# GroupNorm plus 8-head attention block in raw Bass: the start-up semaphore credits on GpSimd and their effect on the PE32/PLO and maxima pipelines

A Trainium2 kernel in raw Bass, reviewed for correctness before it was run.

## The reference

~~~python
import numpy as np
import jax
import jax.numpy as jnp
def _softmax(x, axis=-1):
    return jax.nn.softmax(x, axis=axis)
def _gelu(x):
    return jax.nn.gelu(x, approximate=True)
def _silu(x):
    return jax.nn.silu(x)
def _sigmoid(x):
    return jax.nn.sigmoid(x)
def _layernorm(x, axis=-1, eps=1e-5):
    m = jnp.mean(x, axis=axis, keepdims=True)
    v = jnp.var(x, axis=axis, keepdims=True)
    return (x - m) / jnp.sqrt(v + eps)
def _scatter_add(tgt, idx, src, axis=0):
    return tgt.at[idx].add(src)
def _segment_sum(src, seg, n):
    return jax.ops.segment_sum(src, seg, n)
kernel_name = 'mk_conv_preact_d1_conv_nchw512_015b0d'
def setup_inputs(seed: int = 0):
    np.random.seed(seed)
    _w = jnp.asarray
    def _rec_inputs():
        import jax
        import jax.numpy as jnp
        _gk = jax.random.key(seed)
        x = -0.0001732 + 1 * jax.random.normal(jax.random.fold_in(_gk, 1), (4, 512, 48, 48), jnp.float32)
        return x
    x = _rec_inputs()
    def _L0_conv_setup():
        import jax, jax.numpy as jnp
        import numpy as np
        HEADS = 8
        key = jax.random.key(seed)
        ks = jax.random.split(key, 6)
        b, c, w, h = (4, 512, 48, 48)
        qc, vc = (512, 512)
        s = 1.0 / np.sqrt(c)
        return {'x': jax.random.normal(ks[0], (b, c, w, h), dtype=jnp.float32), 'Wq': jax.random.normal(ks[1], (qc, c), dtype=jnp.float32) * s, 'Wk': jax.random.normal(ks[2], (qc, c), dtype=jnp.float32) * s, 'Wv': jax.random.normal(ks[3], (vc, c), dtype=jnp.float32) * s, 'Wsc': jax.random.normal(ks[4], (vc, c), dtype=jnp.float32) * s, 'gamma': jax.random.normal(ks[5], (1, vc, 1, 1), dtype=jnp.float32)}
    _L0_conv_all = _L0_conv_setup()
    _L0_conv_in = {k: v for k, v in _L0_conv_all.items() if k in ('Wq', 'Wk', 'Wv', 'Wsc', 'gamma', )}
    del _L0_conv_all
    return {
        "x": x,
        "L0_conv_Wq": _L0_conv_in["Wq"],
        "L0_conv_Wk": _L0_conv_in["Wk"],
        "L0_conv_Wv": _L0_conv_in["Wv"],
        "L0_conv_Wsc": _L0_conv_in["Wsc"],
        "L0_conv_gamma": _L0_conv_in["gamma"],
    }
def reference(x, L0_conv_Wq, L0_conv_Wk, L0_conv_Wv, L0_conv_Wsc, L0_conv_gamma):
    import jax
    import jax.numpy as jnp
    def _L0_conv_ref(x, Wq, Wk, Wv, Wsc, gamma):
        import jax, jax.numpy as jnp
        import numpy as np
        HEADS = 8
        b, c, w, h = x.shape
        n = w * h
        dq = Wq.shape[0] // HEADS
        dv = Wv.shape[0] // HEADS
        q = jnp.einsum('bchw,oc->bohw', x, Wq).reshape(b, HEADS, dq, n)
        k = jnp.einsum('bchw,oc->bohw', x, Wk).reshape(b, HEADS, dq, n)
        v = jnp.einsum('bchw,oc->bohw', x, Wv).reshape(b, HEADS, dv, n)
        attn = jax.nn.softmax(jnp.einsum('bhdn,bhdm->bhnm', q, k), axis=-1)
        out = jnp.einsum('bhnm,bhdm->bnhd', attn, v)
        out = out.reshape(b, w, h, HEADS * dv).transpose(0, 3, 1, 2)
        sc = jnp.einsum('bchw,oc->bohw', x, Wsc)
        return gamma * out + sc
    def _gn(v, G=32, eps=1e-5):
        B_, C_, H_, W_ = v.shape
        g = v.reshape(B_, G, C_ // G, H_, W_)
        m = jnp.mean(g, axis=(2, 3, 4), keepdims=True)
        s = jnp.var(g, axis=(2, 3, 4), keepdims=True)
        return ((g - m) / jnp.sqrt(s + eps)).reshape(v.shape)
    def _ln_c(v, eps=1e-6):
        m = jnp.mean(v, axis=1, keepdims=True)
        s = jnp.var(v, axis=1, keepdims=True)
        return (v - m) / jnp.sqrt(s + eps)
    def _ln_t(v, eps=1e-5):
        m = jnp.mean(v, axis=-1, keepdims=True)
        s = jnp.var(v, axis=-1, keepdims=True)
        return (v - m) / jnp.sqrt(s + eps)
    def _to_tokens(v):
        B_, C_, H_, W_ = v.shape
        return v.reshape(B_, C_, H_ * W_).transpose(0, 2, 1)
    def _from_tokens(t, like):
        B_, C_, H_, W_ = like.shape
        return t.transpose(0, 2, 1).reshape(B_, C_, H_, W_)
    x = x + _L0_conv_ref(_gn(x), L0_conv_Wq, L0_conv_Wk, L0_conv_Wv, L0_conv_Wsc, L0_conv_gamma)
    return x
_drawn_inputs = setup_inputs
def setup_inputs(seed=0):
    import zlib
    import numpy as np
    out = dict(_drawn_inputs(seed))
    spreads = {}
    factors = {}
    for name, (base, spread) in spreads.items():
        noise = np.random.default_rng([zlib.crc32(name.encode()), seed]).standard_normal(out[name].shape)
        drawn = base * np.exp(spread * noise) if base else spread * noise
        out[name] = jnp.asarray(drawn.astype(out[name].dtype))
    for name, factor in factors.items():
        out[name] = (out[name] * factor).astype(out[name].dtype)
    return out
~~~

## The kernel before

This version failed with a data race:

~~~text
RaceCondition: Single-core race (core 0)
WRITE(PLO) without proper synchronization with prior op WRITE(PLO) which is Pool instruction #13, but this WRITE is only synchronized with Pool instructions through #11.
Prior Instruction I-17152 :  PL Memset out=[dt.float16@PLO_set:[[2304, 128], [1, 2]]] mode=Const constant=0  update:S[s_pfree]+=3
Current Instruction I-17153 :  PL Memset out=[dt.float16@PLO_set:[[2304, 128], [1, 2]]] mode=Const constant=0  update:S[s_mxf]+=2
~~~

~~~python
from contextlib import ExitStack
import concourse.bass as bass
from concourse import mybir
F32 = mybir.dt.float32
F16 = mybir.dt.float16
BF16 = mybir.dt.bfloat16
ALU = mybir.AluOpType
ACT = mybir.ActivationFunctionType
AX = mybir.AxisListType
P = 128
BATCH, C, N = 4, 512, 48 * 48
HEADS = 8
D = C // HEADS
CT = C // P
BLOCKS = HEADS // 2
CH = 384
NCH = N // CH
QT = CH // P
MT = N // P
V1 = 2 * D + 1
OW = V1 + 1
PB = 3
PAIR = 2 * CH
PARTS = N // PAIR
GROUP = C // 32
EPS = 1e-5
WS = 64.0
QS = 8.0
ONE = 256.0
SS = QS * QS
UNITS = NCH * MT
U_W, U_GN, U_SC, U_V, U_QK, U_SHIFT, U_FIN = 4 * CT, 2, CT * 3, MT, NCH, 1, 3
def build(nc, x, wq, wk, wv, wsc, gamma, out):
    ctx = ExitStack()
    with ctx:
        def sb(name, shape, dt):
            return ctx.enter_context(nc.sbuf_tensor(name, shape, dt))
        def sem(name):
            return ctx.enter_context(nc.semaphore(name))
        QH = sb("QH", [P, 2, 2, N], F16)
        KH = sb("KH", [P, 2, 2, N], F16)
        QB = sb("QB", [P, 2, 2, N], F16)
        KB = sb("KB", [P, 2, 2, N], F16)
        V = sb("V", [P, MT, HEADS * V1], F16)
        xh = sb("xh", [P, CT, N], F16)
        xl = sb("xl", [P, CT, N], F16)
        WT = sb("WT", [P, 4, 2, CT, C], F16)
        PE32 = sb("PE32", [P, PB, PAIR], F32)
        PLO = sb("PLO", [P, PB, PAIR], F16)
        xr = sb("xr", [P, N], F32)
        attn = sb("attn", [P, N], F32)
        Oe = sb("Oe", [P, 2, QT, V1], F32)
        gam = sb("gam", [P, C], F32)
        identf = sb("identf", [P, P], F32)
        identh = sb("identh", [P, P], F16)
        gmat = sb("gmat", [P, P], F32)
        mx3 = sb("mx3", [P, 2, MT * PARTS], F32)
        cmx = sb("cmx", [P, 2 * MT], F32)
        cneg = sb("cneg", [P, 2 * MT], F32)
        c16 = sb("c16", [P, 4 * MT], F16)
        cT = sb("cT", [4 * MT, P], F16)
        rc = sb("rc", [P, 2, QT, 1], F32)
        stat = sb("stat", [P, CT, NCH, 6], F32)
        mv = sb("mv", [P, CT, 2], F32)
        gn = sb("gn", [P, 10, CT], F32)
        gn_mean, gn_dev, gn_sq, gn_var, gn_ve, gn_root, gn_r, gn_a, gn_b, gn_rstd = (
            gn[:, i, :] for i in range(10))
        SL = [ctx.enter_context(nc.psum_tensor(f"SL{i}", [P, 2, 512], F32)) for i in range(2)]
        MX = ctx.enter_context(nc.psum_tensor("MX", [P, 2, 512], F32))
        OB = ctx.enter_context(nc.psum_tensor("OB", [P, 2, 512], F32))
        stage = PE32[:, :, :].rearrange("p a n -> p (a n)")[:, 0:2 * PAIR].bitcast(F16).rearrange(
            "p (s a n) -> p s a n", s=2, a=4)
        wnat = [t[:, :, :].rearrange("p t n -> p (t n)").bitcast(F32) for t in (xh, xl)]
        xrc = xr[:, :].rearrange("p (s n) -> p s n", s=3)
        s_const = sem("s_const")
        s_wld = sem("s_wld")
        s_gam = sem("s_gam")
        s_d = sem("s_d")
        s_hi = sem("s_hi")
        s_dfree = sem("s_dfree")
        s_score = sem("s_score")
        s_exp = sem("s_exp")
        s_rest = sem("s_rest")
        s_restp = sem("s_restp")
        s_pfree = sem("s_pfree")
        s_mx = sem("s_mx")
        s_mxf = sem("s_mxf")
        s_oe = sem("s_oe")
        s_rc = sem("s_rc")
        s_pool = sem("s_pool")
        s_post = sem("s_post")
        s_cc = sem("s_cc")
        s_ct = sem("s_ct")
        s_crow = sem("s_crow")
        s_pack = [sem(f"s_pack{i}") for i in range(2)]
        s_qk = sem("s_qk")
        s_gx = [sem(f"s_gx{i}") for i in range(2)]
        s_gd = sem("s_gd")
        s_gt = sem("s_gt")
        s_gh = sem("s_gh")
        s_gv = sem("s_gv")
        s_mark = sem("s_mark")
        s_phase = sem("s_phase")
        s_gn0 = sem("s_gn0")
        s_gn = sem("s_gn")
        s_gs = sem("s_gs")
        s_ld = [sem(f"s_ld{i}") for i in range(3)]
        s_add = sem("s_add")
        s_st = [sem(f"s_st{i}") for i in range(3)]
        block = ctx.enter_context(nc.Block())
        class At:
            def __init__(self):
                self.d = self.hi = self.blk = self.gn = self.ring = self.qk = self.mxblk = 0
            def goto_body(self, b):
                self.d = self.d + b * (U_GN + U_SC + U_V + BLOCKS * (U_QK + U_SHIFT + U_FIN))
                self.hi = self.hi + b * (U_V + BLOCKS * U_QK)
                self.blk = self.blk + b * BLOCKS
                self.gn = self.gn + b
                self.ring = self.ring + b * (BLOCKS + 4)
                self.qk = self.qk + b * BLOCKS
                self.mxblk = self.mxblk + b * BLOCKS
                return self
        def program(eng, do):
            at = At()
            do.weights(at)
            do.norm(at, 0)
            do.shortcut(at, 0)
            do.values(at)
            do.qk(at, 0)
            do.maxima(at)
            do.shift(at, 0)
            do.qk(at, 1)
            def body(b, at, last):
                for j in range(BLOCKS):
                    following = not last or j + 1 < BLOCKS
                    do.attend(at, b, j, following)
                    if following:
                        do.shift(at, (j + 1) % 2)
                    do.finish(at, b, j)
                    if j == BLOCKS - 2 and not last:
                        do.norm(at, b + 1)
                        do.shortcut(at, b + 1)
                    if j == BLOCKS - 1 and not last:
                        do.values(at)
                    if not last or j + 2 < BLOCKS:
                        do.qk(at, (j + 2) % BLOCKS)
            def placed(b):
                a = At()
                a.__dict__.update(at.__dict__)
                return a.goto_body(b)
            with eng.Fori(0, BATCH - 1) as b:
                body(b, placed(b), False)
            body(BATCH - 1, placed(BATCH - 1), True)
        def attend_chunks(eng, chunk):
            chunk(0, True)
            with eng.Fori(1, NCH) as c:
                chunk(c, False)
        def exps_before(at):
            return at.blk * UNITS
        @block.sync
        def _(sp):
            class Do:
                def weights(self, at):
                    for i, w in enumerate((wq, wk, wv, wsc)):
                        dst = wnat[i // 2][:, (i % 2) * CT * C:(i % 2 + 1) * CT * C]
                        sp.dma_start(dst.rearrange("p (t c) -> p t c", t=CT),
                                     w.rearrange("(t p) c -> p t c", p=P)).then_inc(s_wld, 16)
                    sp.dma_start(gam[:, :], gamma.partition_broadcast(P)).then_inc(s_gam, 16)
                def norm(self, at, b):
                    sp.wait_ge(s_d, at.d)
                    for s in range(3):
                        sp.wait_ge(s_st[s], 16 * at.ring)
                    for n in range(2 * CT):
                        if n >= 2:
                            sp.wait_ge(s_gd, 2 * CT * at.gn + n - 1)
                        sp.dma_start((xr, attn)[n % 2][:, :],
                                     x[bass.ds(b * C + (n % CT) * P, P), :]).then_inc(s_gx[n % 2], 16)
                    at.gn += 1
                    at.d += U_GN
                def piece(self, at, n):
                    sp.wait_ge(s_st[n % 3], 16 * (at.ring + n // 3))
                def shortcut(self, at, b):
                    def load(n):
                        self.piece(at, n)
                        sp.dma_start(xrc[:, n % 3, :], x[bass.ds(b * C + (n // 3) * P, P),
                                     (n % 3) * PAIR:(n % 3 + 1) * PAIR]).then_inc(s_ld[n % 3], 16)
                    sp.wait_ge(s_gd, 2 * CT * at.gn)
                    for n in range(3):
                        load(n)
                    for n in range(U_SC):
                        sp.wait_ge(s_add, 3 * at.ring + n + 1)
                        sp.dma_start(out[bass.ds(b * C + (n // 3) * P, P),
                                     (n % 3) * PAIR:(n % 3 + 1) * PAIR], xrc[:, n % 3, :]
                                     ).then_inc(s_st[n % 3], 16)
                        if n + 3 < U_SC:
                            load(n + 3)
                    at.ring += CT
                    at.d += U_SC
                def values(self, at):
                    at.d += U_V
                    at.hi += U_V
                def qk(self, at, j):
                    par = j % 2
                    with sp.Fori(0, NCH // 2) as a:
                        for u in range(2):
                            q0 = a * PAIR + u * CH
                            sp.wait_ge(s_qk, at.qk * NCH + a * 2 + u + 1)
                            for h in range(2):
                                hp = slice(h * D, (h + 1) * D)
                                for to, lane, part in ((QH, 0, 0), (QB, 0, 0), (KH, 0, 1), (KH, D, 1),
                                                       (QH, D, 2), (KB, 0, 3)):
                                    sp.dma_start(to[lane:lane + D, par, h, bass.ds(q0, CH)],
                                                 stage[hp, u, part, :]).then_inc(s_pack[u], 16)
                    at.qk += 1
                    at.d += U_QK
                    at.hi += U_QK
                def maxima(self, at):
                    at.mxblk += 1
                def shift(self, at, par):
                    sp.wait_ge(s_ct, at.mxblk)
                    for h in range(2):
                        for r in range(2):
                            row = (2 * r + h) * MT
                            sp.dma_start(QB[D + r:D + r + 1, par, h, :].rearrange("o (a n) -> o a n", n=P),
                                         cT[row:row + MT, :]).then_inc(s_crow, 16)
                    at.d += U_SHIFT
                def attend(self, at, b, j, following):
                    for n in range(3):
                        self.piece(at, n)
                        sp.dma_start(xrc[:, n, :], out[bass.ds(b * C + j * P, P), n * PAIR:(n + 1) * PAIR]
                                     ).then_inc(s_ld[n], 16)
                    at.blk += 1
                    at.mxblk += 1 if following else 0
                def finish(self, at, b, j):
                    for n in range(3):
                        sp.wait_ge(s_add, 3 * at.ring + n + 1)
                        sp.dma_start(out[bass.ds(b * C + j * P, P), n * PAIR:(n + 1) * PAIR],
                                     xrc[:, n, :]).then_inc(s_st[n], 16)
                    at.ring += 1
                    at.d += U_FIN
            program(sp, Do())
            for s in range(3):
                sp.wait_ge(s_st[s], 16 * BATCH * (CT + BLOCKS))
        @block.tensor
        def _(pe):
            def claim(at):
                pe.wait_ge(s_exp, exps_before(at))
                pe.wait_ge(s_dfree, at.d)
                pe.sem_inc(s_phase, 1)
            def three(dst, terms):
                n = 0
                for lhs, rhs in terms:
                    last = pe.matmul(dst, lhs, rhs, start=n == 0, stop=n == len(terms) - 1)
                    n += 1
                return last
            PARTS3 = [(0, 0), (0, 1), (1, 0)]
            xp = (xh, xl)
            class Do:
                def weights(self, at):
                    pe.wait_ge(s_const, 5)
                    pe.wait_ge(s_wld, 64)
                    for w in range(4):
                        wn = wnat[w // 2][:, (w % 2) * CT * C:(w % 2 + 1) * CT * C].rearrange(
                            "p (t c) -> p t c", t=CT)
                        for t in range(CT):
                            n = w * CT + t
                            if n >= 2:
                                pe.wait_ge(s_dfree, n - 1)
                            for o in range(CT):
                                last = pe.transpose(SL[n % 2][:, 0, o * P:(o + 1) * P],
                                                    wn[:, o, t * P:(t + 1) * P], identf[:, :])
                            last.then_inc(s_d, 1)
                    at.d += U_W
                    at.hi += U_W
                def norm(self, at, b):
                    claim(at)
                    pe.wait_ge(s_gv, 3 * at.gn + 1)
                    pe.matmul(SL[0][:, 0, 0:CT], gmat[:, :], mv[:, :, 0], start=True, stop=True).then_inc(s_d, 1)
                    pe.wait_ge(s_gv, 3 * at.gn + 2)
                    pe.matmul(SL[1][:, 0, 0:CT], gmat[:, :], gn_var, start=True, stop=True).then_inc(s_d, 1)
                    at.gn += 1
                    at.d += U_GN
                def shortcut(self, at, b):
                    pe.wait_ge(s_gd, 2 * CT * at.gn)
                    claim(at)
                    with pe.Fori(0, CT // 2) as a:
                        for n in range(6):
                            pe.wait_ge(s_dfree, at.d + a * 6 + n - 1)
                            for u in range(2):
                                q0 = (n % 3) * PAIR + u * CH
                                last = three(SL[n % 2][:, u, 0:CH], [
                                    (WT[:, 3, wp, t, bass.ds(a * 2 * P + (n // 3) * P, P)],
                                     xp[p][:, t, q0:q0 + CH]) for t in range(CT) for wp, p in PARTS3])
                            last.then_inc(s_d, 1)
                    at.ring += CT
                    at.d += U_SC
                def values(self, at):
                    claim(at)
                    with pe.Fori(0, MT // 2) as a:
                        for u in range(2):
                            pe.wait_ge(s_dfree, at.d + a * 2 + u - 1)
                            three(SL[u][:, 0, :], [
                                (xp[p][:, t, bass.ds(a * 2 * P + u * P, P)], WT[:, 2, wp, t, :])
                                for t in range(CT) for wp, p in PARTS3]).then_inc(s_d, 1)
                    at.d += U_V
                    at.hi += U_V
                def qk(self, at, j):
                    claim(at)
                    with pe.Fori(0, NCH // 2) as a:
                        for u in range(2):
                            pe.wait_ge(s_dfree, at.d + a * 2 + u - 1)
                            for w in range(2):
                                last = three(SL[u][:, w, 0:CH], [
                                    (WT[:, w, wp, t, j * P:(j + 1) * P],
                                     xp[p][:, t, bass.ds(a * PAIR + u * CH, CH)])
                                    for t in range(CT) for wp, p in PARTS3])
                            last.then_inc(s_d, 1)
                    at.qk += 1
                    at.d += U_QK
                    at.hi += U_QK
                def top(self, dst, par, c, k):
                    i, h, t = k // (2 * PARTS), k // PARTS % 2, k % PARTS
                    for u in range(2):
                        k0 = t * PAIR + u * CH
                        last = pe.matmul(dst[:, u, 0:CH], QH[:, par, h, bass.ds(c * CH + i * P, P)],
                                         KH[:, par, h, k0:k0 + CH], start=True, stop=True)
                    last.then_inc(s_mx, 1)
                def maxima(self, at):
                    for u in range(2):
                        pe.wait_ge(s_pack[u], 12 * 16 * (NCH // 2) * at.qk)
                    claim(at)
                    with pe.Fori(0, NCH) as c:
                        for k in range(MT):
                            pe.wait_ge(s_mxf, c * MT + k)
                            self.top((MX, SL[0], SL[1])[k % 3], 0, c, k)
                    pe.wait_ge(s_mxf, UNITS + 2)
                    at.mxblk += 1
                def shift(self, at, par):
                    claim(at)
                    pe.wait_ge(s_cc, 3 * at.mxblk)
                    pe.transpose(SL[0][0:4 * MT, 0, :].bitcast(F16)[:, 0:P], c16[:, :], identh[:, :]
                                 ).then_inc(s_d, 1)
                    at.d += U_SHIFT
                def attend(self, at, b, j, following):
                    par = j % 2
                    for u in range(2):
                        pe.wait_ge(s_pack[u], 12 * 16 * (NCH // 2) * at.qk)
                    pe.wait_ge(s_crow, 64 * at.mxblk)
                    claim(at)
                    def weigh(q, kk):
                        if kk % 3 < 2:
                            pe.wait_ge(s_rest, 12 * q + 2 * (kk // 3) + kk % 3 + 1)
                        else:
                            pe.wait_ge(s_restp, 12 * q + 2 * (kk // 3) + 2)
                        if kk == 0:
                            pe.wait_ge(s_oe, q)
                        for h in range(2):
                            v0 = (2 * j + h) * V1
                            for i in range(QT):
                                s0 = h * CH + i * P
                                acc = OB[:, h, i * OW:i * OW + V1]
                                upper = PE32[:, kk % PB, s0:s0 + P].bitcast(BF16)[:, 1:2 * P:2]
                                pe.matmul(acc, upper, V[:, kk, v0:v0 + V1], start=kk == 0 and i == 0,
                                          stop=False, skip_group_check=True)
                                last = pe.matmul(acc[:, D:V1], PLO[:, kk % PB, s0:s0 + P],
                                                 V[:, kk, v0 + D:v0 + V1], start=False,
                                                 stop=kk == MT - 1 and i == QT - 1, skip_group_check=True)
                        last.then_inc(s_pfree, 1)
                    def chunk(c, first):
                        q = at.blk * NCH + c
                        for k in range(MT):
                            if not (first and k < 2):
                                pe.wait_ge(s_exp, q * MT + k - 1)
                            for h in range(2):
                                pe.matmul(SL[k % 2][:, h, 0:CH], KH[:, par, h, k * P:(k + 1) * P],
                                          QH[:, par, h, bass.ds(c * CH, CH)], start=True, stop=False)
                                last = pe.matmul(SL[k % 2][:, h, 0:CH], KB[0:D + 2, par, h, k * P:(k + 1) * P],
                                                 QB[0:D + 2, par, h, bass.ds(c * CH, CH)],
                                                 start=False, stop=True)
                            last.then_inc(s_score, 1)
                            if following:
                                pe.wait_ge(s_mxf, (at.mxblk * NCH + c) * MT + k + 2)
                                self.top(MX, 1 - par, c, k)
                            if k >= 2:
                                weigh(q, k - 2)
                            elif not first:
                                weigh(q - 1, MT + k - 2)
                    attend_chunks(pe, chunk)
                    for kk in (MT - 2, MT - 1):
                        weigh(at.blk * NCH + NCH - 1, kk)
                    at.blk += 1
                    at.mxblk += 1 if following else 0
                def finish(self, at, b, j):
                    claim(at)
                    pe.wait_ge(s_post, at.blk * NCH)
                    for n in range(U_FIN):
                        if n >= 2:
                            pe.wait_ge(s_dfree, at.d + n - 1)
                        for u in range(2):
                            for i in range(QT):
                                t = (n * 2 + u) * QT + i
                                last = pe.transpose(SL[n % 2][:, u, i * P:(i + 1) * P],
                                                    attn[:, t * P:(t + 1) * P], identf[:, :])
                        last.then_inc(s_d, 1)
                    at.ring += 1
                    at.d += U_FIN
            program(pe, Do())
        @block.scalar
        def _(act):
            class Do:
                def weights(self, at):
                    for n in range(U_W):
                        act.wait_ge(s_d, n + 1)
                        act.activation(WT[:, n // CT, 0, n % CT, :], SL[n % 2][:, 0, :], ACT.Copy,
                                       scale=WS).then_inc(s_hi, 1)
                    at.d += U_W
                    at.hi += U_W
                def norm(self, at, b):
                    act.wait_ge(s_gv, 3 * at.gn + 3)
                    act.activation(gn_root, gn_ve, ACT.Sqrt).then_inc(s_gs, 1)
                    for t in range(CT):
                        act.wait_ge(s_gt, CT * at.gn + t + 1)
                        act.activation(xh[:, t, :], (xr, attn)[t % 2][:, :], ACT.Copy).then_inc(s_gh, 1)
                    at.gn += 1
                    at.d += U_GN
                def shortcut(self, at, b):
                    at.ring += CT
                    at.d += U_SC
                def values(self, at):
                    with act.Fori(0, MT // 2) as a:
                        for u in range(2):
                            act.wait_ge(s_d, at.d + a * 2 + u + 1)
                            vv = V[:, bass.ds(a * 2 + u, 1), :].rearrange("p a (h x) -> p (a h) x", x=V1)
                            act.activation(vv[:, :, D:2 * D],
                                           SL[u][:, 0, :].rearrange("p (h d) -> p h d", d=D),
                                           ACT.Copy, scale=QS / WS).then_inc(s_hi, 1)
                    at.d += U_V
                    at.hi += U_V
                def qk(self, at, j):
                    act.wait_ge(s_pfree, exps_before(at) + PB)
                    with act.Fori(0, NCH // 2) as a:
                        for u in range(2):
                            act.wait_ge(s_d, at.d + a * 2 + u + 1)
                            act.wait_ge(s_pack[u], 12 * 16 * (NCH // 2 * at.qk + a))
                            act.activation(stage[:, u, 0:2, :], SL[u][:, :, 0:CH],
                                           ACT.Copy, scale=QS / WS).then_inc(s_hi, 1)
                    at.qk += 1
                    at.d += U_QK
                    at.hi += U_QK
                def maxima(self, at):
                    at.mxblk += 1
                def shift(self, at, par):
                    at.d += U_SHIFT
                def attend(self, at, b, j, following):
                    for u in range(2):
                        act.wait_ge(s_pack[u], 12 * 16 * (NCH // 2) * at.qk)
                    def evacuate(q):
                        act.wait_ge(s_pfree, (q + 1) * MT + PB)
                        act.wait_ge(s_post, q)
                        act.activation(Oe[:, :, :, :],
                                       OB[:, :, 0:QT * OW].rearrange("p h (i x) -> p h i x", x=OW)[:, :, :, 0:V1],
                                       ACT.Copy).then_inc(s_oe, 1)
                    def chunk(c, first):
                        q = at.blk * NCH + c
                        for k in range(MT):
                            if k == 2 and not first:
                                evacuate(q - 1)
                            act.wait_ge(s_score, q * MT + k + 1)
                            act.wait_ge(s_pfree, q * MT + k + 1)
                            act.activation(PE32[:, k % PB, :].rearrange("p (h n) -> p h n", h=2),
                                           SL[k % 2][:, :, 0:CH], ACT.Exp, scale=1.0 / SS).then_inc(s_exp, 1)
                    attend_chunks(act, chunk)
                    evacuate(at.blk * NCH + NCH - 1)
                    at.blk += 1
                    at.mxblk += 1 if following else 0
                def finish(self, at, b, j):
                    at.ring += 1
                    at.d += U_FIN
            program(act, Do())
        @block.vector
        def _(dve):
            class Do:
                def weights(self, at):
                    nc.vector.memset(gn[:, :, :], 0.0).then_inc(s_gn0, 1)
                    nc.vector.memset(KB[D:D + 2, :, :, :], ONE).then_inc(s_const, 1)
                    nc.vector.memset(V[:, :, :].rearrange("p a (h x) -> p (a h) x", x=V1)[:, :, 2 * D:V1],
                                     1.0).then_inc(s_const, 1)
                    for n in range(U_W):
                        dve.wait_ge(s_hi, n + 1)
                        nc.vector.scalar_tensor_tensor(
                            out=WT[:, n // CT, 1, n % CT, :], in0=SL[n % 2][:, 0, :], scalar=WS,
                            in1=WT[:, n // CT, 0, n % CT, :], op0=ALU.mult, op1=ALU.subtract
                            ).then_inc(s_dfree, 1)
                    dve.wait_ge(s_gam, 16)
                    dve.wait_ge(s_gn0, 1)
                    nc.vector.tensor_scalar(gam[:, :], gam[:, :], 1.0 / QS, None, ALU.mult).then_inc(s_const, 1)
                    at.d += U_W
                    at.hi += U_W
                def norm(self, at, b):
                    steps = [at.gn * 9]
                    def link(ins):
                        steps[0] = steps[0] + 1
                        ins.then_inc(s_gn, 1)
                        dve.wait_ge(s_gn, steps[0])
                    tiles = (xr, attn)
                    for t in range(CT):
                        dve.wait_ge(s_gx[t % 2], 16 * (CT * at.gn + t // 2 + 1))
                        for s in range(NCH):
                            last = nc.vector.bn_stats(stat[:, t, s, :], tiles[t % 2][:, s * CH:(s + 1) * CH])
                            if s == NCH - 1:
                                last.then_inc(s_gd, 1)
                    dve.wait_ge(s_gd, 2 * CT * at.gn + CT)
                    nc.vector.tensor_copy(gn_a, gn_b)
                    for t in range(CT):
                        aggr = nc.vector.bn_aggr(mv[:, t, :], stat[:, t, :, :].rearrange("p s x -> p (s x)"))
                    aggr.then_inc(s_gv, 1)
                    dve.wait_ge(s_d, at.d + 1)
                    link(nc.vector.tensor_copy(gn_mean, SL[0][:, 0, 0:CT]))
                    link(nc.vector.tensor_tensor(gn_dev, mv[:, :, 0], gn_mean, ALU.subtract))
                    link(nc.vector.tensor_tensor(gn_sq, gn_dev, gn_dev, ALU.mult))
                    nc.vector.tensor_tensor(gn_var, gn_sq, mv[:, :, 1], ALU.add).then_inc(s_gv, 1)
                    dve.wait_ge(s_d, at.d + 2)
                    nc.vector.tensor_scalar(gn_ve, SL[1][:, 0, 0:CT], EPS, None, ALU.add).then_inc(s_gv, 1)
                    dve.wait_ge(s_gs, at.gn + 1)
                    link(nc.vector.reciprocal(gn_r, gn_root))
                    link(nc.vector.tensor_tensor(gn_a, gn_r, gn_r, ALU.mult))
                    link(nc.vector.tensor_tensor(gn_b, gn_a, gn_ve, ALU.mult))
                    link(nc.vector.tensor_scalar(gn_a, gn_b, -0.5, 1.5, ALU.mult, ALU.add))
                    link(nc.vector.tensor_tensor(gn_rstd, gn_r, gn_a, ALU.mult))
                    link(nc.vector.tensor_copy(gn_b, gn_rstd))
                    nc.vector.tensor_copy(gn_a, gn_b).then_inc(s_dfree, 2)
                    def scale(t):
                        dve.wait_ge(s_gx[t % 2], 16 * (CT * at.gn + 2 + t // 2 + 1))
                        nc.vector.tensor_scalar(tiles[t % 2][:, :], tiles[t % 2][:, :], gn_mean[:, t:t + 1],
                                                gn_rstd[:, t:t + 1], ALU.subtract, ALU.mult).then_inc(s_gt, 1)
                    scale(0)
                    for t in range(CT):
                        if t + 1 < CT:
                            scale(t + 1)
                        dve.wait_ge(s_gh, CT * at.gn + t + 1)
                        nc.vector.tensor_tensor(xl[:, t, :], tiles[t % 2][:, :], xh[:, t, :],
                                                ALU.subtract).then_inc(s_gd, 1)
                    at.gn += 1
                    at.d += U_GN
                def shortcut(self, at, b):
                    with dve.Fori(0, CT // 2) as a:
                        for n in range(6):
                            dve.wait_ge(s_ld[n % 3], 16 * (at.ring + a * 2 + n // 3 + 1))
                            dve.wait_ge(s_d, at.d + a * 6 + n + 1)
                            piece = xrc[:, n % 3, :].rearrange("p (u n) -> p u n", u=2)
                            nc.vector.scalar_tensor_tensor(
                                out=piece, in0=SL[n % 2][:, :, 0:CH], scalar=1.0 / WS, in1=piece,
                                op0=ALU.mult, op1=ALU.add).then_inc(s_add, 1)
                            dve.wait_ge(s_add, 3 * at.ring + a * 6 + n + 1)
                            dve.sem_inc(s_dfree, 1)
                    at.ring += CT
                    at.d += U_SC
                def values(self, at):
                    with dve.Fori(0, MT // 2) as a:
                        for u in range(2):
                            dve.wait_ge(s_hi, at.hi + a * 2 + u + 1)
                            vv = V[:, bass.ds(a * 2 + u, 1), :].rearrange("p a (h x) -> p (a h) x", x=V1)
                            nc.vector.scalar_tensor_tensor(
                                out=vv[:, :, 0:D], in0=SL[u][:, 0, :].rearrange("p (h d) -> p h d", d=D),
                                scalar=QS / WS, in1=vv[:, :, D:2 * D], op0=ALU.mult, op1=ALU.subtract
                                ).then_inc(s_dfree, 1)
                    at.d += U_V
                    at.hi += U_V
                def qk(self, at, j):
                    with dve.Fori(0, NCH // 2) as a:
                        for u in range(2):
                            dve.wait_ge(s_hi, at.hi + a * 2 + u + 1)
                            nc.vector.scalar_tensor_tensor(
                                out=stage[:, u, 2:4, :], in0=SL[u][:, :, 0:CH], scalar=QS / WS,
                                in1=stage[:, u, 0:2, :], op0=ALU.mult, op1=ALU.subtract).then_inc(s_qk, 1)
                            dve.wait_ge(s_qk, at.qk * NCH + a * 2 + u + 1)
                            dve.sem_inc(s_dfree, 1)
                    at.qk += 1
                    at.d += U_QK
                    at.hi += U_QK
                def top(self, src, n, c, k):
                    i, h, t = k // (2 * PARTS), k // PARTS % 2, k % PARTS
                    dve.wait_ge(s_mx, n + k + 1)
                    nc.vector.tensor_reduce(mx3[:, h, bass.ds(c * QT * PARTS + i * PARTS + t, 1)],
                                            src[:, :, 0:CH], AX.XY, ALU.max).then_inc(s_mxf, 1)
                def maxima(self, at):
                    with dve.Fori(0, NCH) as c:
                        for k in range(MT):
                            self.top((MX, SL[0], SL[1])[k % 3], c * MT, c, k)
                    at.mxblk += 1
                def shift(self, at, par):
                    n = 3 * (at.mxblk - 1)
                    dve.wait_ge(s_mxf, at.mxblk * UNITS + 2)
                    nc.vector.tensor_reduce(cmx[:, :], mx3[:, :, :].rearrange("p h (m t) -> p (h m) t", t=PARTS),
                                            AX.X, ALU.max).then_inc(s_cc, 1)
                    dve.wait_ge(s_cc, n + 1)
                    nc.vector.tensor_scalar(c16[:, 0:2 * MT], cmx[:, :], -1.0 / ONE, None, ALU.mult).then_inc(s_cc, 1)
                    dve.wait_ge(s_cc, n + 2)
                    nc.vector.scalar_tensor_tensor(out=c16[:, 2 * MT:], in0=cmx[:, :], scalar=-1.0 / ONE,
                                                   in1=c16[:, 0:2 * MT], op0=ALU.mult, op1=ALU.subtract
                                                   ).then_inc(s_cc, 1)
                    dve.wait_ge(s_d, at.d + 1)
                    dve.wait_ge(s_crow, 64 * (at.mxblk - 1))
                    nc.vector.tensor_copy(cT[:, :], SL[0][0:4 * MT, 0, :].bitcast(F16)[:, 0:P]).then_inc(s_ct, 1)
                    dve.wait_ge(s_ct, at.mxblk)
                    dve.sem_inc(s_dfree, 1)
                    at.d += U_SHIFT
                def attend(self, at, b, j, following):
                    def chunk(c, first):
                        q = at.blk * NCH + c
                        for k in range(MT):
                            if following:
                                self.top(MX, (at.mxblk * NCH + c) * MT, c, k)
                            if k % 3 < 2:
                                dve.wait_ge(s_exp, q * MT + k + 1)
                                nc.vector.tensor_tensor(
                                    PLO[:, k % PB, :], PE32[:, k % PB, :],
                                    PE32[:, k % PB, :].bitcast(BF16)[:, 1:2 * PAIR:2],
                                    ALU.subtract).then_inc(s_rest, 1)
                            if k == 4 and not first:
                                invert(q - 1)
                    def invert(q):
                        dve.wait_ge(s_oe, q + 1)
                        nc.vector.reciprocal(rc[:, :, :, :], Oe[:, :, :, 2 * D:V1]).then_inc(s_rc, 1)
                    attend_chunks(dve, chunk)
                    invert(at.blk * NCH + NCH - 1)
                    at.blk += 1
                    at.mxblk += 1 if following else 0
                def finish(self, at, b, j):
                    for n in range(U_FIN):
                        dve.wait_ge(s_ld[n], 16 * (at.ring + 1))
                        dve.wait_ge(s_d, at.d + n + 1)
                        piece = xrc[:, n, :].rearrange("p (u n) -> p u n", u=2)
                        nc.vector.tensor_tensor(piece, SL[n % 2][:, :, 0:CH], piece, ALU.add).then_inc(s_add, 1)
                        dve.wait_ge(s_add, 3 * at.ring + n + 1)
                        dve.sem_inc(s_dfree, 1)
                    at.ring += 1
                    at.d += U_FIN
            program(dve, Do())
        @block.gpsimd
        def _(pool):
            class Do:
                def weights(self, at):
                    nc.gpsimd.memset(identf[:, :], 0.0).then_inc(s_pool, 1)
                    nc.gpsimd.memset(identh[:, :], 0.0).then_inc(s_pool, 1)
                    nc.gpsimd.memset(gmat[:, :], 1.0 / GROUP).then_inc(s_pool, 1)
                    pool.wait_ge(s_pool, 3)
                    for m in (identf, identh):
                        nc.gpsimd.affine_select(out=m[:, :], in_=m[:, :], compare_op=ALU.not_equal, fill=1.0,
                                                base=0, pattern=[[-1, P]], channel_multiplier=1
                                                ).then_inc(s_const, 1)
                    g = gmat[:, :].rearrange("p (g i) -> p g i", i=GROUP)
                    nc.gpsimd.affine_select(out=g, in_=g, compare_op=ALU.is_ge, fill=0.0, base=0,
                                            pattern=[[-GROUP, P // GROUP], [0, GROUP]], channel_multiplier=1
                                            ).then_inc(s_pool, 1)
                    pool.wait_ge(s_pool, 4)
                    nc.gpsimd.affine_select(out=g, in_=g, compare_op=ALU.is_ge, fill=0.0, base=GROUP - 1,
                                            pattern=[[GROUP, P // GROUP], [0, GROUP]], channel_multiplier=-1
                                            ).then_inc(s_const, 1)
                    nc.gpsimd.memset(PLO[:, 0, 0:2], 0.0).then_inc(s_pfree, PB)
                    nc.gpsimd.memset(PLO[:, 0, 0:2], 0.0).then_inc(s_mxf, 2)
                    at.d += U_W
                    at.hi += U_W
                def norm(self, at, b):
                    at.gn += 1
                    at.d += U_GN
                def shortcut(self, at, b):
                    at.ring += CT
                    at.d += U_SC
                def values(self, at):
                    at.d += U_V
                    at.hi += U_V
                def qk(self, at, j):
                    at.qk += 1
                    at.d += U_QK
                    at.hi += U_QK
                def maxima(self, at):
                    at.mxblk += 1
                def shift(self, at, par):
                    at.d += U_SHIFT
                def attend(self, at, b, j, following):
                    pool.wait_ge(s_d, at.d)
                    def weigh_by(q, c):
                        step = 4 + 2 * q
                        sums = Oe[:, :, :, 0:D]
                        pool.wait_ge(s_oe, q + 1)
                        nc.gpsimd.tensor_tensor(sums, sums, Oe[:, :, :, D:2 * D], ALU.add).then_inc(s_pool, 1)
                        pool.wait_ge(s_rc, q + 1)
                        pool.wait_ge(s_pool, step + 1)
                        nc.gpsimd.tensor_tensor(sums, sums, rc[:, :, :, :].to_broadcast([P, 2, QT, D]),
                                                ALU.mult).then_inc(s_pool, 1)
                        pool.wait_ge(s_pool, step + 2)
                        pool.sem_inc(s_mark, 1)
                        g = gam[:, j * P:(j + 1) * P].rearrange("p (h o d) -> p h o d", h=2, o=1)
                        nc.gpsimd.tensor_tensor(
                            attn[:, bass.ds(c * CH, CH)].rearrange("p (i h d) -> p h i d", h=2, d=D),
                            sums, g.to_broadcast([P, 2, QT, D]), ALU.mult).then_inc(s_post, 1)
                    def chunk(c, first):
                        q = at.blk * NCH + c
                        for k in range(2, MT, 3):
                            pool.wait_ge(s_exp, q * MT + k + 1)
                            for h in range(2):
                                nc.gpsimd.tensor_tensor(
                                    PLO[:, k % PB, h * CH:(h + 1) * CH], PE32[:, k % PB, h * CH:(h + 1) * CH],
                                    PE32[:, k % PB, h * CH:(h + 1) * CH].bitcast(BF16)[:, 1:2 * CH:2],
                                    ALU.subtract).then_inc(s_restp, 1)
                            if k == 8 and not first:
                                weigh_by(q - 1, c - 1)
                    attend_chunks(pool, chunk)
                    weigh_by(at.blk * NCH + NCH - 1, NCH - 1)
                    at.blk += 1
                    at.mxblk += 1 if following else 0
                def finish(self, at, b, j):
                    at.ring += 1
                    at.d += U_FIN
            pool.wait_ge(s_gam, 16)
            program(pool, Do())
def kernel(x, L0_conv_Wq, L0_conv_Wk, L0_conv_Wv, L0_conv_Wsc, L0_conv_gamma):
    import numpy as np
    import concourse.bacc as bacc
    from concourse.bass_utils import run_bass_kernel_spmd
    nc = bacc.Bacc("TRN2", target_bir_lowering=False, num_devices=1, dynamic_dma_scratch_size=1024)
    arrays = {
        "x": np.ascontiguousarray(x).reshape(BATCH * C, N),
        "wq": np.ascontiguousarray(L0_conv_Wq),
        "wk": np.ascontiguousarray(L0_conv_Wk),
        "wv": np.ascontiguousarray(L0_conv_Wv),
        "wsc": np.ascontiguousarray(L0_conv_Wsc),
        "gamma": np.ascontiguousarray(L0_conv_gamma).reshape(C),
    }
    args = [nc.dram_tensor(k, a.shape, F32, kind="ExternalInput").ap() for k, a in arrays.items()]
    out = nc.dram_tensor("out", (BATCH * C, N), F32, kind="ExternalOutput").ap()
    build(nc, *args, out)
    r = run_bass_kernel_spmd(nc, [arrays], core_ids=[0])
    return r.results[0]["out"].reshape(np.shape(x))
~~~

## The change

The kernel computes x + gamma·attention(GN(x)) + shortcut with hand-placed semaphores on five engines. Its fp16 hi/lo splits keep near-fp32 accuracy, and it computes the next block's row maxima while the current block attends. Two semaphores start with credit, so that three PE32 slots and three maxima buffers count as free. The revision takes the two credit-carrying memsets off PLO and gives each its own column of a small `credit` tile.

~~~diff
--- before.py
+++ after.py
@@ -61,8 +61,9 @@
         cT = sb("cT", [4 * MT, P], F16)
         rc = sb("rc", [P, 2, QT, 1], F32)
         stat = sb("stat", [P, CT, NCH, 6], F32)
         mv = sb("mv", [P, CT, 2], F32)
+        credit = sb("credit", [P, 2], F32)
         gn = sb("gn", [P, 10, CT], F32)
         gn_mean, gn_dev, gn_sq, gn_var, gn_ve, gn_root, gn_r, gn_a, gn_b, gn_rstd = (
             gn[:, i, :] for i in range(10))
         SL = [ctx.enter_context(nc.psum_tensor(f"SL{i}", [P, 2, 512], F32)) for i in range(2)]
@@ -656,10 +657,10 @@
                     pool.wait_ge(s_pool, 4)
                     nc.gpsimd.affine_select(out=g, in_=g, compare_op=ALU.is_ge, fill=0.0, base=GROUP - 1,
                                             pattern=[[GROUP, P // GROUP], [0, GROUP]], channel_multiplier=-1
                                             ).then_inc(s_const, 1)
-                    nc.gpsimd.memset(PLO[:, 0, 0:2], 0.0).then_inc(s_pfree, PB)
-                    nc.gpsimd.memset(PLO[:, 0, 0:2], 0.0).then_inc(s_mxf, 2)
+                    nc.gpsimd.memset(credit[:, 0:1], 0.0).then_inc(s_pfree, PB)
+                    nc.gpsimd.memset(credit[:, 1:2], 0.0).then_inc(s_mxf, 2)
                     at.d += U_W
                     at.hi += U_W
                 def norm(self, at, b):
                     at.gn += 1
~~~

## The check

The check is the build for the chip, then a run in the instruction-level simulator with its race detector on. The run must end, and the outputs must be finite and agree with the reference within bounds. The ways it can end:

A. it passes
B. a data race: two accesses to the same memory (SBUF, PSUM or DRAM) that nothing orders, a PSUM bank conflict among them
C. a semaphore race: a wait that different increments can meet, or an increment or clear that is not ordered with a wait and can change what the wait sees
D. deadlock or hang: instructions wait on each other for ever, whether the build finds the cycle, the simulator stops, or the run times out
E. NaN or inf turns up in an output or on the way
F. wrong values: finite, but they differ from the reference by more than the check allows
G. a read of memory that was never written or still holds another tile's data, or an access out of bounds
H. the build refuses the kernel: no space, an operand or instruction that the hardware rules do not allow, or a check of the builder such as low-precision accumulation
I. the chip stops the program with an error

## The review, before the run

**The reported race.** Both memsets wrote `PLO[:, 0, 0:2]` with no wait between them. They now write `credit[:, 0:1]` and `credit[:, 1:2]`, which are disjoint 4-byte columns that nothing reads. PLO has no setup writer left, and every PLO slot is fully written before `weigh` reads it. SBUF comes to about 221 KB per partition plus 1 KB of scratch, under 224 KiB. PSUM uses exactly eight banks.

**s_pfree (Pool +3, then PE).** ACT's first wait is `exps_before(at) + PB` = 3, which only Pool can meet. PE increments only after `s_rest`/`s_restp`, hence after `s_exp`, hence after that ACT wait. For exp unit m, `q * MT + k + 1` = m+1 needs m-2 weighs, so slot m%3 is free. There are 108 weighs per block, which matches `UNITS`.

**s_mxf (Pool +2, then DVE): the place of least trust.**
- In `maxima`, unit m waits for `c * MT + k` = m. That means m-2 reductions, so buffer m%3 is free.
- In `attend`, `+ k + 2` demands every earlier reduction, which is right for the single MX buffer.
- Unit 0 waits for 0, so DVE's first increment is not ordered after Pool's +2. ACT has synchronized only with the preceding `s_pfree` memset.
- Formally, unit 1's wait for 1 could be met by either engine. If Pool were late, PE would only wait longer, so no data hazard follows.
- Pool's credit is posted long before maxima, and `UNITS + 2` is the exact total at the end. A strict semaphore checker could still object.

**s_const.** PE waits for 5: two from DVE and three from Pool. The sixth, the `gam` scaling, sits behind `s_hi` 16, which follows PE's wait. The wait is unambiguous.

**Loop counts.**
- `goto_body` adds 2+12+18+4·(6+1+3) = 72 to d, 18+24 to hi, 8 to ring and 4 each to blk, qk and mxblk. All match one body.
- `s_pack[u]` gets 12·16 per trip and three trips per `qk`.
- `s_rest` and `s_restp` each give 12 per chunk.
- `s_add` gives 3 per ring unit, and `s_st` ends at 16·32 per slot.

**Reuse in flight.**
- `stage` aliases PE32. ACT waits on all weighs before `qk` and on all pack DMAs before exps.
- For Oe and rc, ACT waits on `s_post`, and Pool waits on `s_rc` before it posts.
- For `attn` and `xr`, `norm` waits on `s_d` and `s_st`. Pool waits on `s_d` before it writes `attn`.
- xh and xl alias the raw weights. ACT has seen all 16 weight transposes through `s_d`, and DVE through `s_hi`.
- In DRAM, each read-back of `out` waits for its slot's store.

**Same-engine dependences.** GroupNorm steps go through `link`, nine per batch. Pool's three-step `weigh_by` waits on `s_pool` 4+2q+1 and +2. DVE's shift chain waits on `s_cc`. All are covered.

**PSUM.** In OB, only i==0 at kk==0 sets `start`. It clears the bits of that head's whole bank, so i=1 and i=2 overwrite on first touch, as the Trainium skill's "PSUM — Partial Sum Buffer" page describes. Evacuation waits for all weighs, and the next chunk's kk==0 waits on `s_oe`. SL, MX and OB never see two engines on one bank at once.

**Progress.** PE runs score k before weigh k-2. Exp k needs weigh k-3. Evacuation at k==2 needs the previous chunk's weigh 17, issued at k==1. No cycle was found.

**Values and layout.** QH·KH + QB·KB gives q·k_hi + q_hi·k_lo minus the row max, carried as two fp16 rows times 256. Exponents therefore stay near or below 0. V's 8× scale is undone in `gam`. The denominator uses the same upper+PLO split. `mx3`, `stat` and KB/QB rows 0:66 are fully written before use. The output layout matches channel = head·64+d.

Chances: A 56%, B 9%, C 23%, D 3%, E 1%, F 4%, G 1%, H 2%, I 1%.

Forecast: A

## The result

The version failed with a semaphore race.

~~~text
SemaphoreRace: DVE (I-13677) increments semaphore 112:s_mxf from 2 to 3 and is not ordered after PE (I-2175)'s wait for it >= 1, which can be met by Pool (I-17153) (incremented it to 2) and also by this update: on hardware the wait may pass after either.
~~~

## The repair

A later version passed the same check. Against the failing version:

~~~diff
--- before.py
+++ after.py
@@ -62,7 +62,6 @@
         rc = sb("rc", [P, 2, QT, 1], F32)
         stat = sb("stat", [P, CT, NCH, 6], F32)
         mv = sb("mv", [P, CT, 2], F32)
-        credit = sb("credit", [P, 2], F32)
         gn = sb("gn", [P, 10, CT], F32)
         gn_mean, gn_dev, gn_sq, gn_var, gn_ve, gn_root, gn_r, gn_a, gn_b, gn_rstd = (
             gn[:, i, :] for i in range(10))
@@ -330,11 +329,13 @@
                     for u in range(2):
                         pe.wait_ge(s_pack[u], 12 * 16 * (NCH // 2) * at.qk)
                     claim(at)
-                    with pe.Fori(0, NCH) as c:
+                    def chunk(c, first):
                         for k in range(MT):
-                            pe.wait_ge(s_mxf, c * MT + k)
+                            if not (first and k < 3):
+                                pe.wait_ge(s_mxf, c * MT + k - 2)
                             self.top((MX, SL[0], SL[1])[k % 3], 0, c, k)
-                    pe.wait_ge(s_mxf, UNITS + 2)
+                    attend_chunks(pe, chunk)
+                    pe.wait_ge(s_mxf, UNITS)
                     at.mxblk += 1
                 def shift(self, at, par):
                     claim(at)
@@ -380,7 +381,7 @@
                                                  start=False, stop=True)
                             last.then_inc(s_score, 1)
                             if following:
-                                pe.wait_ge(s_mxf, (at.mxblk * NCH + c) * MT + k + 2)
+                                pe.wait_ge(s_mxf, (at.mxblk * NCH + c) * MT + k)
                                 self.top(MX, 1 - par, c, k)
                             if k >= 2:
                                 weigh(q, k - 2)
@@ -438,7 +439,7 @@
                     at.d += U_V
                     at.hi += U_V
                 def qk(self, at, j):
-                    act.wait_ge(s_pfree, exps_before(at) + PB)
+                    act.wait_ge(s_pfree, exps_before(at))
                     with act.Fori(0, NCH // 2) as a:
                         for u in range(2):
                             act.wait_ge(s_d, at.d + a * 2 + u + 1)
@@ -455,8 +456,9 @@
                 def attend(self, at, b, j, following):
                     for u in range(2):
                         act.wait_ge(s_pack[u], 12 * 16 * (NCH // 2) * at.qk)
+                    act.wait_ge(s_pfree, exps_before(at))
                     def evacuate(q):
-                        act.wait_ge(s_pfree, (q + 1) * MT + PB)
+                        act.wait_ge(s_pfree, (q + 1) * MT)
                         act.wait_ge(s_post, q)
                         act.activation(Oe[:, :, :, :],
                                        OB[:, :, 0:QT * OW].rearrange("p h (i x) -> p h i x", x=OW)[:, :, :, 0:V1],
@@ -467,7 +469,8 @@
                             if k == 2 and not first:
                                 evacuate(q - 1)
                             act.wait_ge(s_score, q * MT + k + 1)
-                            act.wait_ge(s_pfree, q * MT + k + 1)
+                            if not (first and k < PB):
+                                act.wait_ge(s_pfree, q * MT + k - PB + 1)
                             act.activation(PE32[:, k % PB, :].rearrange("p (h n) -> p h n", h=2),
                                            SL[k % 2][:, :, 0:CH], ACT.Exp, scale=1.0 / SS).then_inc(s_exp, 1)
                     attend_chunks(act, chunk)
@@ -591,7 +594,7 @@
                     at.mxblk += 1
                 def shift(self, at, par):
                     n = 3 * (at.mxblk - 1)
-                    dve.wait_ge(s_mxf, at.mxblk * UNITS + 2)
+                    dve.wait_ge(s_mxf, at.mxblk * UNITS)
                     nc.vector.tensor_reduce(cmx[:, :], mx3[:, :, :].rearrange("p h (m t) -> p (h m) t", t=PARTS),
                                             AX.X, ALU.max).then_inc(s_cc, 1)
                     dve.wait_ge(s_cc, n + 1)
@@ -658,8 +661,6 @@
                     nc.gpsimd.affine_select(out=g, in_=g, compare_op=ALU.is_ge, fill=0.0, base=GROUP - 1,
                                             pattern=[[GROUP, P // GROUP], [0, GROUP]], channel_multiplier=-1
                                             ).then_inc(s_const, 1)
-                    nc.gpsimd.memset(credit[:, 0:1], 0.0).then_inc(s_pfree, PB)
-                    nc.gpsimd.memset(credit[:, 1:2], 0.0).then_inc(s_mxf, 2)
                     at.d += U_W
                     at.hi += U_W
                 def norm(self, at, b):
~~~

## Which parts matter

Each of these was run through the same check:

- the repair without its part at lines 65 to 65 (from `credit = sb("credit", [P, 2], F32)`) of the failing version: passed the check
- only the part of the repair at lines 333 to 337 (from `with pe.Fori(0, NCH) as c:`) of the failing version: failed with a data race ("PsumBankConflict: PSUM bank conflict (core 0): DVE READ(MX) and the earlier PE WRITE(MX) both use PSUM bank 4, partitions 0-31, and nothing orders them: the earlier instruction is PE instruction #721 and engine DVE is only synchronized with PE instructions through #716. Two engines may not access one 2048-byte PSUM bank within the same 32-partition quadrant at the same time, reads included and whether or not their bytes overlap (here partitions 0-127 on PE and 0-127 on DVE): the bank is one single-ported RAM per partition and the hardware does not arbitr")
- only the part of the repair at lines 594 to 662 (from `dve.wait_ge(s_mxf, at.mxblk * UNITS + 2)`) of the failing version: deadlocked ("DeadlockException: Deadlock detected! / simulate(): machine quiescent with 6 timeline(s) still parked — deadlock: /   core 0 I-11570: parked on SemWait { wait: SyncWait { sync_type: semaphore, id: 110, ant_name: Some("s_pfree"), wait_mode: sem_ge_imm, wait_value: Some(3), wait_reg: None }, receive_overhead_ns: 4 }")
- the repair without its part at lines 333 to 337 (from `with pe.Fori(0, NCH) as c:`) of the failing version: deadlocked ("DeadlockException: Deadlock detected! / simulate(): machine quiescent with 5 timeline(s) still parked — deadlock: /   core 0 I-13839: parked on SemWait { wait: SyncWait { sync_type: semaphore, id: 103, ant_name: Some("s_d"), wait_mode: sem_ge_imm, wait_value: Some(55), wait_reg: None }, receive_overhead_ns: 11 }")
- the repair without its part at lines 383 to 441 (from `pe.wait_ge(s_mxf, (at.mxblk * NCH + c) * MT + k + 2)`) of the failing version: deadlocked ("DeadlockException: Deadlock detected! / simulate(): machine quiescent with 6 timeline(s) still parked — deadlock: /   core 0 I-11621: parked on SemWait { wait: SyncWait { sync_type: semaphore, id: 110, ant_name: Some("s_pfree"), wait_mode: sem_ge_imm, wait_value: Some(3), wait_reg: None }, receive_overhead_ns: 4 }")
- the repair without its part at lines 458 to 459 (from `def evacuate(q):`) of the failing version: deadlocked ("DeadlockException: Deadlock detected! / simulate(): machine quiescent with 31 timeline(s) still parked — deadlock: /   core 0 I-11768: parked on SemWait { wait: SyncWait { sync_type: semaphore, id: 110, ant_name: Some("s_pfree"), wait_mode: sem_ge_reg, wait_value: None, wait_reg: Some("Activation_tmp_11764") }, receive_overhead_ns: 4 }")

## Why

**The fault.** Two engines increment `s_mxf` with nothing ordering them around PE's first waits. Pool posts a credit with `nc.gpsimd.memset(credit[:, 1:2], 0.0).then_inc(s_mxf, 2)`. DVE adds one per reduction in `top`. In `maxima`, PE waits with `pe.wait_ge(s_mxf, c * MT + k)`, so number the units m = 18c + k: unit m waits for m.

The message can be counted out:
- Only PE's unit 1 (c=0, k=1) waits for 1. The attend waits start at (1·6+0)·18+0+2 = 110.
- DVE's step from 2 to 3 is its first increment, the reduction of unit 0. That reduction needs only `s_mx` >= 1, which comes from unit 0's last matmul, issued before PE's wait for 1. Nothing places the increment after that wait.
- Pool's I-17153 carries the +2; the earlier race message prints the same id with `S[s_mxf]+=2`.
- No wait orders that credit before PE. `s_const` is raised before it. The chain ACT, DVE, SP, PE through `s_pfree` >= 3 covers only the preceding memset.

So the wait for 1 can be met by Pool's +2 or by DVE's +1, which is what the detector reports. The change did not create this. The earlier version has the same increments and waits, and its run stopped at the two PLO memsets.

**What removes it.** Deleting Pool's `s_mxf` credit leaves DVE as the only incrementer. The repair without lines 333–337 shows that this deletion does the work. It keeps `c * MT + k`, no semaphore race is reported, and the stop comes later, at a wait for `s_d` >= 55. The counts 16+2+12+18+6+1 make that DVE's wait in `shift`. In code order PE's `UNITS + 2` = 110 comes before PE's transpose in `shift`. DVE makes 108 increments, so PE would hold there and DVE waits for PE's transpose.

This is a cure, not a silencing. A wait for m with credit 2 and a wait for m-2 without credit demand the same reductions. The other edits keep that arithmetic true:
- Lines 333–337 alone, with the credit kept, let unit 3 wait for 1. Pool's 2 meets that, and PE can overwrite MX before DVE has finished reading it. The run gives that bank conflict. #721 is unit 3's first matmul if #716 is unit 0's last and only matmuls are counted.
- Lines 594–662 alone, and the repair without 383–441, both park on `s_pfree` >= 3. ACT's `qk` wait comes first in code order and PE's `weigh` in `attend` comes later. ACT waits for credit that no longer exists.
- Without 458–459, a register-valued `s_pfree` wait parks. By the code this is ACT's `evacuate` in chunk 1 at k == 2, which needs 18+3 = 21. PE's next weigh, kk == 0 of chunk 1, waits for the `s_oe` that this evacuation would give, so the count stays at 18.
- The edit that lowers ACT's exp wait to `q * MT + k - PB + 1` has no run of its own. With the old `q * MT + k + 1` and no credit, unit 0's exp would wait for a weigh that needs that exp (not run).

Removing the `credit` tile has nothing to do with the result: the repair without line 65 passes.

**Not settled.** No run keeps Pool's `s_pfree` credit while dropping only the `s_mxf` one, so it is unknown whether `s_pfree` would also have been reported. A smaller fix, one `pe.wait_ge(s_mxf, 2)` before unit 0, was not run either.

## On a chip

By the code, the reported race harms no data. Unit 1 writes SL[0] for the first time after `claim(at)` freed it, so the ambiguous wait guards nothing, and for every later unit a late credit only makes PE wait for more reductions. This rests on the kernel's arithmetic; no chip run is shown.

## The review in hindsight

The review found the cause and chose another letter. It wrote "Formally, unit 1's wait for 1 could be met by either engine" and named `s_mxf` the place of least trust. It then answered the point with "If Pool were late, PE would only wait longer, so no data hazard follows." It did add that "A strict semaphore checker could still object", and gave C 23%.

That sentence is true, but it answers whether data can go wrong. The check runs with a race detector, and a wait that different increments can meet is itself a failure there, harmless or not.

The second closing step, "Pool's credit is posted long before maxima", is about timing and not order. The review had already noted that ACT had synchronized only with the preceding `s_pfree` memset, which leaves no wait it listed that reaches the `s_mxf` one. The earlier race message said the same of adjacent Pool instructions: the second memset was "only synchronized with Pool instructions through #11".

One more step would have settled it. DVE's first increment needs only unit 0's `s_mx`, whose matmul PE issues before its wait for 1, so that increment can run beside the wait.

The slot arithmetic for `s_mxf` and `s_pfree`, and the removal of the PLO race, were right.

## What to carry to other kernels

When a semaphore is pre-loaded with credit by one engine and then raised by another, take each early wait and list every increment that could meet it, the credit included. If the second engine's increment can come before that wait and nothing orders the credit ahead of it, the detector can report a semaphore race even where both orders are safe. Folding the credit into the thresholds leaves one incrementer, but every wait that could then never be met must be lowered with it, and lowering a wait while the credit stays can free a buffer too early: the partial versions here that changed only some of the waits ended in a bank conflict or a deadlock.
